# A change to a kernel

A Trainium2 kernel in raw Bass. Each change is traced through the code before it is run; then its result is given, and at the end why.

## The inputs

From the reference program:

~~~python
kernel_name = 'mk_adaln_attn_ffn_d1_seqx_r8_23c13e'
~~~

The reference program's inputs, by name, type and shape:

~~~text
x: float32 [32, 32, 256]
cond_2048: float32 [32, 256]
L0_cond_ada_w: float32 [256, 1536]
L0_cond_ada_b: float32 [1536]
L0_cond_qkv_w: float32 [256, 6144]
L0_cond_qkv_b: float32 [6144]
L0_cond_out_w: float32 [2048, 256]
L0_cond_out_b: float32 [256]
L0_cond_ffn_w1: float32 [256, 1024]
L0_cond_ffn_b1: float32 [1024]
L0_cond_ffn_w2: float32 [1024, 256]
L0_cond_ffn_b2: float32 [256]
L0_attn_Wz: float32 [256, 256]
L0_attn_bz: float32 [256]
L0_attn_Wn: float32 [256, 256]
L0_attn_bn: float32 [256]
L0_cond2_coupling: float32 [256, 256]
L0_cond2_bias: float32 [256]
L0_ffn_Wr: float32 [16, 256]
L0_ffn_br: float32 [16]
L0_ffn_W1: float32 [1024, 256]
L0_ffn_W2: float32 [256, 1024]
~~~

## The kernel

This version passes the check below. Parts that the changes do not touch are left out, as marked.

~~~python
from contextlib import ExitStack
import concourse.bass as bass
from concourse import mybir
ALU = mybir.AluOpType
ACT = mybir.ActivationFunctionType
F32 = mybir.dt.float32
F16 = mybir.dt.float16
BF16 = mybir.dt.bfloat16
AX_X = mybir.AxisListType.X
P = 128
B, T, D = 32, 32, 256
N = B * T
KB = D // P
H, DH = 16, 128
QUAD = 4
NQUAD = H // QUAD
HALF = N // 2
NH = N // HALF
G = N // P
NB4 = P // T
MLP = 4 * D
MB = MLP // P
NBLK, TOPK = 16, 4
LN_EPS = 1e-6
SCALE = float(DH) ** -0.5
DT, EPSILON, ALPHA, BETA, CLAMP = 0.01, 0.08, 0.7, 0.8, 20.0
# ... lines 27 to 32 stand in the diff
                  ("bz", KB), ("bn", KB), ("c2_b", KB)):
    VEC[_name] = (_at, _at + _n)
    _at += _n
NVEC = _at
SHIFT1, SCALE1, GATE1, SHIFT2, SCALE2, GATE2 = range(6)
NBANK = 5
# ... lines 39 to 43 left out
CSCALE = 64.0
SPLIT_ORDER = [("qk", 0), ("v", 0), ("v", 1), ("qk", 1), ("qk", 2), ("o", 0), ("o", 1), ("qk", 3)]
WSCALE = 16.0
def build(nc, xT, condT, ada_w, vecs, br, wqk, wv, wo, ffn_w1, ffn_w2, wzT, wnT, coupT, wrT, w1T, w2T, out):
    with ExitStack() as ctx:
        def sb(name, shape, dt=F32):
            return ctx.enter_context(nc.sbuf_tensor(name, shape, dt))
        def sem(name):
            return ctx.enter_context(nc.semaphore(name))
        bank = [ctx.enter_context(nc.psum_tensor(f"bank{i}", [P, 512], F32)) for i in range(NBANK)]
        score = ctx.enter_context(nc.psum_tensor("score", [P, 2, 512], F32))
        spare = ctx.enter_context(nc.psum_tensor("spare", [P, 512], F32))
        x_sb = sb("x_sb", [P, KB, N])
        cond_sb = sb("cond_sb", [P, KB, B])
        adaw_sb = sb("adaw_sb", [P, KB, 6 * D])
# ... lines 59 to 64 left out
        f2_sb = sb("f2_sb", [P, MB, D])
# ... lines 66 to 70 left out
        wr_sb = sb("wr_sb", [P, KB, NBLK])
        w1_sb = sb("w1_sb", [P, KB, MLP])
        w2_sb = sb("w2_sb", [P, MB, D])
# ... lines 74 to 77 left out
        square = sb("square", [P, KB, HALF])
# ... lines 79 to 113 left out
        nneg = square[:, 0]
        tn = sb("tn", [P, HALF])
        npos = sb("npos", [P, HALF])
        za = sb("za", [P, HALF])
# ... lines 118 to 123 stand in the diff
        gelu_of = (npos[:], za[:])
# ... lines 125 to 132 stand in the diff
        q_group = centred[:, 0, 0:KB * P].rearrange("p (k n) -> p k n", k=KB)
        th16 = sb("th16", [P, KB * B], F16)
        th32 = sb("th32", [P, KB * B])
        thlo = sb("thlo", [P, KB * B], F16)
# ... lines 137 to 154 stand in the diff
        mask = sb("mask", [P, G, NBLK], BF16)
        maskx = ao_sb[:].rearrange("p j n -> p (j n)").bitcast(BF16).rearrange("p (g n) -> p g n", g=G)
        osb = x1
        def v_(name, j=None):
            a, b = VEC[name]
            return vec[:, a:b] if j is None else vec[:, a + j:a + j + 1]
# ... lines 161 to 163 left out
        qk_loaded = [sem(f"qk_loaded{j}") for j in range(QUAD)]
# ... lines 165 to 177 left out
        act_step = sem("act_step")
# ... lines 179 to 189 left out
        ptx_ready = sem("ptx_ready")
# ... lines 191 to 199 left out
        mlp_split = sem("mlp_split")
        hid_high_ready = sem("hid_high_ready")
        hid_low_ready = sem("hid_low_ready")
        coup_ready = sem("coup_ready")
# ... lines 204 to 221 stand in the diff
        act_mask_ready = sem("act_mask_ready")
        maskb_ready = sem("maskb_ready")
# ... lines 224 to 226 left out
        gelu_ready = sem("gelu_ready")
# ... lines 228 to 230 left out
        AFTER = NQUAD * USES_PER_PASS
        USE_F1 = [AFTER, AFTER + MB + KB]
        USE_GRU = [AFTER + 2 * MB + KB, AFTER + 2 * (MB + KB) + 2 * KB]
# ... lines 234 to 242 stand in the diff
            return start * (USES_PER_PASS // NBANK) + use // NBANK + 1
        NPAR = USES_PER_PASS // NBANK
        NSPLIT = len(SPLIT_ORDER)
        def split_arrays(kind, part):
            if kind == "qk":
                return wqk_sb[:, part].rearrange("p k w d -> p (k w d)"), wqk_pair[:, part % 2]
            if kind == "v":
                return wv_sb[:, part], wv_pair[:, :, part]
            o = slice(part * QUAD // 2, (part + 1) * QUAD // 2)
            return wo_sb[:, o].rearrange("p j n -> p (j n)"), wo_pair[:, :, o].rearrange("p c j n -> p c (j n)")
        def mlp_arrays(t):
# ... lines 254 to 261 stand in the diff
                self.eng, self.sem, self.n, self.base = eng, semaphore, 0, 0
            def step(self, ins):
                ins.then_inc(self.sem, 1)
                self.n += 1
            def wait(self):
                self.eng.wait_ge(self.sem, self.base + self.n)
        def runs(groups):
            out_runs, first = [], 0
            for n in range(1, len(groups) + 1):
                if n == len(groups) or groups[n] != groups[n - 1] + 1:
                    out_runs.append((groups[first], groups[n - 1] + 1))
                    first = n
# ... lines 274 to 285 left out
        def _(sp):
# ... lines 287 to 293 left out
            for dst, src in ((br_sb, br), (f1_sb, ffn_w1), (f2_sb, ffn_w2), (wz_sb, wzT), (wn_sb, wnT),
                             (coup_sb, coupT), (wr_sb, wrT), (w1_sb, w1T), (w2_sb, w2T)):
                sp.dma_start(dst[:], src).then_inc(late_loaded, 16)
            with sp.Fori(0, NQUAD - 1) as i:
                for t, (kind, part) in enumerate(SPLIT_ORDER):
# ... lines 299 to 301 left out
                    if kind == "qk":
                        sp.dma_start(wqk_sb[:, part],
                                     wqk[bass.ds(i * QUAD + QUAD + part, 1)].rearrange("a p k w d -> (a p) k w d")
                                     ).then_inc(qk_loaded[part], 16)
# ... lines 306 to 308 left out
                    else:
                        sp.dma_start(wo_sb[:], wo[:, bass.ds(i * QUAD + QUAD, QUAD)]).then_inc(o_loaded, 16)
# ... lines 311 to 319 left out
        def _(pool):
# ... lines 321 to 323 left out
            own.wait()
            nc.gpsimd.affine_select(out=ident[:], in_=ident[:], compare_op=ALU.not_equal, fill=1.0, base=0,
# ... lines 326 to 335 stand in the diff
                    kind, part = SPLIT_ORDER[t]
                    loaded = {"qk": qk_loaded[part % QUAD], "v": v_loaded, "o": o_loaded}[kind]
                    w, _ = split_arrays(kind, part)
                    pool.wait_ge(loaded, i * 16 + 16)
                    nc.gpsimd.tensor_tensor(w, w, wscale[:], ALU.mult).then_inc(scaled_ready, 1)
                def split(t):
                    w, pair = split_arrays(*SPLIT_ORDER[t])
                    pool.wait_ge(w_high_ready, i * NSPLIT + t + 1)
                    nc.gpsimd.tensor_tensor(pair[:, 1], w, pair[:, 0], ALU.subtract).then_inc(split_ready, 1)
                def place_low(j):
                    for q in range(NB4):
                        s = slice(q * T, (q + 1) * T)
                        pool.wait_ge(high_placed, i * (QUAD * NB4) + NB4 * j + q + 1)
                        nc.gpsimd.tensor_tensor(ptx[s, 1, :, s], pt[s], ptx[s, 0, :, s], ALU.subtract
                                                ).then_inc(ptx_ready, 1)
                scale(0)
                for t in range(NSPLIT):
# ... lines 353 to 355 left out
                    if t == 3:
                        pool.wait_ge(split_ready, i * NSPLIT + t + 1)
                        place_low(0)
                        pool.wait_ge(ptx_ready, i * (QUAD * NB4) + NB4)
                pool.wait_ge(split_ready, i * NSPLIT + NSPLIT)
                for j in range(1, QUAD):
# ... lines 362 to 368 stand in the diff
                for t in parts:
# ... lines 370 to 405 stand in the diff
            act.dma_start(cond_sb[:], condT).then_inc(small_loaded, 16)
            act.dma_start(adaw_sb[:], ada_w).then_inc(small_loaded, 16)
# ... lines 408 to 419 left out
            def roots(n):
                nc.scalar.activation(rstd[:, n % NH], rstd[:, n % NH], ACT.Exp, scale=-0.5).then_inc(rstd_ready, 1)
            def x1_high(n):
                h = n % NH
                for k in range(KB):
                    s = slice(h * HALF, (h + 1) * HALF)
                    act.wait_ge(normed, n * KB + k + 1)
                    nc.scalar.activation(x1_pair[:, 0, k, s], drive[:, k, s], ACT.Copy).then_inc(x1_high_ready, 1)
# ... lines 428 to 432 left out
            own.wait()
# ... lines 434 to 438 left out
            with act.Fori(0, NQUAD) as i:
                def high(use, dst, bias=None):
                    act.wait_ge(full[bank_of(use)], i * NPAR + count_of(use))
                    src = bank[bank_of(use)][:]
# ... lines 443 to 519 left out
            def mlp_high(t):
                w, high_part, _ = mlp_arrays(t)
                act.wait_ge(mlp_scaled, t + 1)
                nc.scalar.activation(high_part, w, ACT.Copy).then_inc(mlp_high_ready, 1)
# ... lines 524 to 528 left out
            for h in range(NH):
                logs(NH + h)
                own.wait()
# ... lines 532 to 535 left out
            for h in range(NH):
                for m in range(MB):
# ... lines 538 to 542 left out
                    use = USE_F1[h] + m
                    empty(use, gelu_of[n % 2], ACT.Gelu, bias=v_("ffn_b1", m), scale=1.0 / WSCALE)
# ... lines 545 to 560 stand in the diff
                    use = USE_GRU[h] + 2 * ob
                    if n >= 2:
                        act.wait_ge(z_used, n - 1)
                    empty(use, tz_of[n % 2], ACT.Tanh, bias=hb[:, ob:ob + 1], scale=0.5)
                    empty(use + 1, nn_of[n % 2], ACT.Identity, bias=v_("bn", ob))
                    if n:
                        drive_bias(n - 1)
                    act.wait_ge(gate_in, n + 1)
# ... lines 569 to 599 stand in the diff
            last_gelu(0)
            for h, (places, groups) in enumerate(LAST):
                for m in range(MB):
                    n = h * MB + m
                    act.wait_ge(masked, n + 1)
                    nc.scalar.activation(masked_pair[:, places, m, 0], gelu_of[n % 2].rearrange("p (g n) -> p g n", n=P),
                                         ACT.Copy).then_inc(masked_high_ready, 1)
                    if n == 2:
                        last_gelu(1)
                    if n in ACT_EXPANDS_LATE:
                        nc.scalar.activation(*mask_of(ACT_EXPANDS_LATE[n]), ACT.Copy).then_inc(act_mask_ready, 1)
        @block.tensor
        def _(pe):
            def mm(dst, lhsT, rhs, start, stop, **kw):
                return nc.tensor.matmul(dst, lhsT, rhs, start=start, stop=stop, **kw)
            def parts3(dst, a, b):
                return sum3(dst, ((a, b),))
            def sum3(dst, operands, start=True, stop=True):
                for n, (a, b) in enumerate(operands):
                    mm(dst, a[:, 0], b[:, 0], start and n == 0, False)
                    mm(dst, a[:, 0], b[:, 1], False, False)
                    last = mm(dst, a[:, 1], b[:, 0], False, stop and n == len(operands) - 1)
                return last
            def mean_of(src, n):
                h = n % NH
                for k in range(KB):
                    last = mm(score[:, h], ones[:], src[:, k, h * HALF:(h + 1) * HALF], k == 0, k == KB - 1)
                last.then_inc(mean_ready, 1)
            def var_of(n):
                for k in range(KB):
                    pe.wait_ge(square_ready, n * KB + k + 1)
                    last = mm(var_bank(n), ones[:], square_of[n % NH][k], k == 0, k == KB - 1)
# ... lines 632 to 639 left out
            for c in range(6 * KB):
                for k in range(KB):
                    last = mm(bank[0][:, c * B:(c + 1) * B], adaw_sb[:, k, c * P:(c + 1) * P], cond_sb[:, k],
# ... lines 643 to 645 left out
            with pe.Fori(0, NQUAD) as i:
                def fill(use):
# ... lines 648 to 660 left out
                def scores(j):
# ... lines 662 to 665 left out
                    for g in range(G):
                        q, k = (qk_sb[:, j % 2, w, :, g * P:(g + 1) * P] for w in range(2))
                        last = parts3(score[:, g // 4, (g % 4) * P:(g % 4 + 1) * P], q, k)
# ... lines 669 to 729 left out
            def fill(use):
                pe.wait_ge(free[bank_of(use)], count_of(use))
                return bank[bank_of(use)]
            def product(use, weights, rhs, nk):
                dst = fill(use)
                for k in range(nk):
                    last = mm(dst[:], weights(k), rhs(k), k == 0, k == nk - 1)
# ... lines 737 to 743 left out
            def hidden_layer(h):
                pe.wait_ge(x1_ready, NH + h + 1)
                if h == 0:
                    pe.wait_ge(mlp_split, 4)
# ... lines 748 to 752 left out
            def output_layer(h):
                if h == 0:
                    pe.wait_ge(mlp_split, 8)
                dst = [fill(USE_F2[h] + ob) for ob in range(KB)]
                for m in range(MB):
                    pe.wait_ge(hid_low_ready, h * MB + m + 1)
                    for ob in range(KB):
                        s = slice(m * D + ob * P, m * D + (ob + 1) * P)
                        hi, lo = (hid_pair[:, m, c, h * HALF:(h + 1) * HALF] for c in range(2))
                        mm(dst[ob][:], f2_parts[0][:, s], hi, m == 0, False)
                        mm(dst[ob][:], f2_parts[0][:, s], lo, False, False)
                        last = mm(dst[ob][:], f2_parts[1][:, s], hi, False, m == MB - 1)
                        if m == MB - 1:
                            last.then_inc(full[bank_of(USE_F2[h] + ob)], 1)
            def gates(h):
                pe.wait_ge(x3_ready, (h + 1) * KB)
                for ob in range(KB):
                    for w, weights in enumerate((wz_sb, wn_sb)):
                        product(USE_GRU[h] + 2 * ob + w, lambda k: weights[:, k, ob * P:(ob + 1) * P],
                                lambda k: acc[:, k, h * HALF:(h + 1) * HALF], KB)
            hidden_layer(0)
            output_layer(0)
            hidden_layer(1)
# ... lines 776 to 795 stand in the diff
                        for part in parts:
# ... lines 797 to 817 stand in the diff
                places, groups = LAST[h]
                if n == 0:
# ... lines 820 to 824 left out
                for g in range(len(groups)):
                    last = mm(mask_bank(n)[:, g * P:(g + 1) * P], maskx[:, places.start + g, m * P:(m + 1) * P],
                              ident[:], True, True)
                last.then_inc(maskb_ready, 1)
# ... lines 829 to 831 left out
            for h, (places, groups) in enumerate(LAST):
                dst = [fill(USE_G2[h] + ob) for ob in range(KB)]
                for k in range(MB):
                    pe.wait_ge(h_ready, h * MB + k + 1)
                    for ob in range(KB):
                        s = slice(k * D + ob * P, k * D + (ob + 1) * P)
                        hi, lo = (masked_pair[:, places, k, c] for c in range(2))
                        mm(dst[ob][:], w2_pair[:, 0, s], hi, k == 0, False)
                        mm(dst[ob][:], w2_pair[:, 0, s], lo, False, False)
                        last = mm(dst[ob][:], w2_pair[:, 1, s], hi, False, k == MB - 1)
                        if k == MB - 1:
                            last.then_inc(full[bank_of(USE_G2[h] + ob)], 1)
# ... lines 844 to 847 left out
        def _(dve):
# ... lines 849 to 854 left out
            def mod(c, k, h):
                nb = HALF // T
# ... lines 857 to 877 left out
            def modulate(n, shift, scale, dst, apart=False):
# ... lines 879 to 884 left out
                for k in range(KB):
                    last = V.tensor_tensor(tok(dst[:, k, s]), tok(dst[:, k, s]), mod(shift, k, h), ALU.add)
# ... lines 887 to 925 left out
                def low(use, hi, lo, bias=None):
                    pairs[0] += 1
                    dve.wait_ge(high_ready, i * PAIRS + pairs[0])
                    if bias is None:
                        ins = V.tensor_tensor(lo, bank[bank_of(use)][:], hi, ALU.subtract)
                    else:
                        ins = V.scalar_tensor_tensor(lo, bank[bank_of(use)][:], bias, hi, ALU.add, ALU.subtract)
                    ins.then_inc(free[bank_of(use)], 1)
# ... lines 934 to 1014 left out
            def hidden_lows(h):
                for m in range(MB):
                    n = h * MB + m
                    hi, lo = (hid_pair[:, m, c, h * HALF:(h + 1) * HALF] for c in range(2))
# ... lines 1019 to 1022 left out
            def residual(h):
                s = slice(h * HALF, (h + 1) * HALF)
                for ob in range(KB):
# ... lines 1026 to 1031 left out
                    V.tensor_tensor(acc[:, ob, s], acc[:, ob, s], tmp, ALU.add).then_inc(x3_ready, 1)
            def min_gru(h):
                s = slice(h * HALF, (h + 1) * HALF)
                for ob in range(KB):
# ... lines 1036 to 1049 left out
                    own.wait()
                    own.step(V.scalar_tensor_tensor(npos[:], tn[:], 0.5, npos[:], ALU.mult, ALU.add))
                    own.wait()
                    own.step(V.tensor_tensor(zb, zb, npos[:], ALU.mult))
                    own.wait()
                    a0, b0 = tok(za[:])[:, :, 0:1], tok(zb)[:, :, 0:1]
                    own.step(V.scalar_tensor_tensor(b0, a0, 0.5, b0, ALU.mult, ALU.add))
                    own.wait()
                    own.step(V.memset(a0, 0.0))
                    own.wait()
                    own.step(V.tensor_tensor_scan(npos[:], za[:], zb, 0.0, ALU.mult, ALU.add))
# ... lines 1061 to 1068 stand in the diff
            own.step(V.tensor_scalar(coup_rest[:], coup_sb[:], CSCALE, None, ALU.mult))
            own.wait()
            own.step(V.tensor_copy(coup_parts[0][:], coup_rest[:]))
            own.wait()
            own.step(V.tensor_tensor(coup_parts[1][:], coup_rest[:], coup_parts[0][:], ALU.subtract))
            own.wait()
            V.tensor_scalar(hb[:], v_("bz"), 0.5, None, ALU.mult).then_inc(coup_ready, 1)
            bias2 = sq[:].rearrange("p (k b) -> p k b", k=KB)
            own.step(V.tensor_tensor(bias2, ada[:, GATE2], v_("ffn_b2").unsqueeze(2).broadcast_to([P, KB, B]), ALU.mult))
            own.wait()
            for k in range(KB):
                own.step(V.tensor_tensor(tok(acc[:, k]), tok(acc[:, k]),
                                         bias2[:, k].unsqueeze(2).broadcast_to([P, B, T]), ALU.add))
            own.wait()
            residual(0)
            hidden_lows(1)
            dve.wait_ge(hid_low_ready, NH * MB)
            min_gru(0)
# ... lines 1087 to 1101 stand in the diff
                    own.step(ins)
                    return own.n
# ... lines 1104 to 1172 stand in the diff
            own.wait()
            for g in range(G):
                own.step(V.max(top8[:, g], lg[:, g]))
            own.wait()
            for g in range(G):
                own.step(V.match_replace(lgr[:, g], top8[:, g], lg[:, g], -BIG))
            own.wait()
            V.tensor_scalar(mask[:], lgr[:, :, 0:NBLK], -BIG, None, ALU.is_equal).then_inc(chosen, 1)
# ... lines 1181 to 1183 left out
            for h, (places, groups) in enumerate(LAST):
                if G - 1 in groups:
                    dve.wait_ge(gelu_ready, 2)
                def low_part(m):
                    n = h * MB + m
                    dve.wait_ge(masked_high_ready, n + 1)
                    V.tensor_tensor(masked_pair[:, places, m, 1], gelu_of[n % 2].rearrange("p (g n) -> p g n", n=P),
                                    masked_pair[:, places, m, 0], ALU.subtract).then_inc(h_ready, 1)
# ... lines 1192 to 1201 left out
            for h, (places, groups) in enumerate(LAST):
                for ob in range(KB):
                    use = USE_G2[h] + ob
                    wait_full(use)
                    at = 0
# ... lines 1207 to 1213 left out
def kernel(**inputs):
# ... lines 1215 to 1218 left out
    def rows(w, *shape):
# ... lines 1220 to 1251 left out
~~~

## The check

Each version is built for the chip and then run in the instruction-level simulator with its race detector on. The run must end, and the outputs must be finite and agree with the reference within bounds. A version can fail by a data race, a semaphore race, a deadlock, NaN or inf, wrong values, a read of memory that it has not written, or a refusal by the build. The simulator fills memory that was never written with NaN and refuses most reads of bytes that still belong to an earlier tile. The race detector takes semaphore waits and drains, with what follows from them, as order. Queue order serves between TensorE's matmuls and transposes, except in the row-tile case below; on another engine it does not order a compute instruction's write after an earlier compute instruction's read, whatever the distance. It also counts as data races, when nothing orders them, two engines on one PSUM bank and 32-partition quadrant, reads included; two matmuls from different row tiles of one tiling mode into one bank and quadrant; and two Pool instructions in which different Q7 cores both read or both write the same 16 partitions, the cores being counted from each operand's start partition. A wait on an engine's compute instruction covers its earlier compute instructions. Most reads of SBUF or PSUM bytes last written under another tensor's name are refused, padding included.

## Change 1, to the kernel above

~~~diff
--- before.py
+++ after.py
@@ -27,6 +27,17 @@
 UNROLL = 4
 STAGE_H = (0.5 * DT, 0.5 * DT, DT, DT / 6.0)
 BIG = 3.0e38
+PSHIFT = ALPHA / BETA
+def recovery_rows():
+    rows = [[1.0, 0.0, 0.0, 0.0, 0.0]]
+    def slope(s):
+        row = [-EPSILON * BETA * c for c in rows[s]]
+        row[s + 1] += EPSILON
+        return row
+    for s in range(3):
+        rows.append([a + STAGE_H[s] * b for a, b in zip(rows[0], slope(s))])
+    rows.append([(-a + b + 2.0 * c + d) / 3.0 + STAGE_H[3] * e for a, b, c, d, e in zip(*rows, slope(3))])
+    return rows
 VEC = {}
 _at = 0
 for _name, _n in (("ada_b", 12), ("q_b", H), ("k_b", H), ("v_b", H), ("out_b", KB), ("ffn_b1", MB), ("ffn_b2", KB),
@@ -118,6 +129,7 @@
         zb = square[:, 1]
         f1_pair = wqk_sb[:].rearrange("p j k w d -> p (j k w d)").bitcast(F16).rearrange("p (c n) -> p c n", c=2)
         f2_parts = (wv_sb[:].rearrange("p k n -> p (k n)").bitcast(F16), wo_sb[:].rearrange("p j n -> p (j n)").bitcast(F16))
+        w1_pair = f2_sb[:].rearrange("p m n -> p (m n)").bitcast(F16).rearrange("p (c n) -> p c n", c=2)
         w2_pair = f1_sb[:].rearrange("p k n -> p (k n)").bitcast(F16).rearrange("p (c n) -> p c n", c=2)
         masked_pair = big[:, :].bitcast(F16).rearrange("p (s m c n) -> p s m c n", s=G, m=MB, c=2)
         hid_pair = big[:, :].bitcast(F16).rearrange("p (m c n) -> p m c n", m=MB, c=2)
@@ -125,8 +137,12 @@
         centred_of = ((centred[:, 0], centred[:, 1]), (nn_[:], tn[:]))
         square_of = ((square[:, 0], square[:, 1]), (npos[:], za[:]))
         drive = sb("drive", [P, KB, N])
-        dbias = sb("dbias", [P, T, KB * B])
-        qp = sb("qp", [P, 4, 2 * KB * B])
+        drive_pair = sb("drive_pair", [P, 2, T, KB * B], F16)
+        c2_shifted = sb("c2_shifted", [P, KB])
+        scaled_eye = sb("scaled_eye", [P, P], F16)
+        qs = sb("qs", [P, 4, KB * B])
+        ps = sb("ps", [P, KB * B])
+        pscaled = sb("pscaled", [P, 5, KB * B])
         padded = adaw_sb[:].rearrange("p k n -> p (k n)")[:, 0:KB * (T + UNROLL) * B].rearrange(
             "p (k t b) -> p k t b", k=KB, t=T + UNROLL)
         trace = padded[:, :, UNROLL - 1:]
@@ -137,18 +153,11 @@
         sq = sb("sq", [P, KB * B])
         cub = sb("cub", [P, KB * B])
         base = sb("base", [P, KB * B])
-        qd = sb("qd", [P, 2, KB * B])
-        pc = sb("pc", [P, 3, KB * B])
-        pfac = sb("pfac", [P, 6, KB * B])
-        pterm = sb("pterm", [P, 2, KB * B])
-        bp = sb("bp", [P, KB * B])
-        lin = sb("lin", [P, 2, KB * B])
-        lin4 = sb("lin4", [P, KB * B])
-        d6 = sb("d6", [P, KB * B])
-        comb = sb("comb", [P, KB * B])
+        lin = sb("lin", [P, 3, KB * B])
         pacc = sb("pacc", [P, KB * B])
-        pend = sb("pend", [P, KB * B])
         qn = sb("qn", [P, KB * B])
+        q_high = sb("q_high", [P, KB, P], F16)
+        q_low = sb("q_low", [P, KB, P], F16)
         lg = sb("lg", [P, G, NBLK + TOPK])
         top8 = sb("top8", [P, G, 8])
         lgr = sb("lgr", [P, G, NBLK + TOPK])
@@ -204,18 +213,21 @@
         x3_ready = sem("x3_ready")
         gate_in = sem("gate_in")
         z_used = sem("z_used")
-        dbias_ready = sem("dbias_ready")
+        drive_high = sem("drive_high")
+        drive_low = sem("drive_low")
+        eye_ready = sem("eye_ready")
         tn_ready = sem("tn_ready")
         q_ready = sem("q_ready")
         clip_ready = sem("clip_ready")
-        pacc_ready = sem("pacc_ready")
+        p_scaled = sem("p_scaled")
+        q_high_ready = sem("q_high_ready")
+        q_low_ready = sem("q_low_ready")
         trace_done = sem("trace_done")
         th16_ready = sem("th16_ready")
         th32_ready = sem("th32_ready")
         lo_ready = sem("lo_ready")
         coupled = sem("coupled")
         p_ready = sem("p_ready")
-        bp_ready = sem("bp_ready")
         logits_ready = sem("logits_ready")
         chosen = sem("chosen")
         mask_ready = sem("mask_ready")
@@ -234,9 +246,10 @@
         USE_F2 = [AFTER + MB, AFTER + 2 * MB + KB + 2 * KB]
         USE_G2 = [AFTER + 2 * (MB + KB) + 2 * KB * NH + KB * h for h in range(NH)]
         LAST = [(slice(G // 2, G), list(range(G // 2 - 1, G - 1))), (slice(0, G // 2), [G - 1, *range(G // 2 - 1)])]
-        FIRST_HIDDEN = 4
-        GELU_AT = (9, 13)
-        LOGITS_AT = 14
+        HIDDEN_AT = {n: range(5 * (n - 4), 5 * (n - 3)) for n in range(4, 10)} | {
+            n: range(30 + 6 * (n - 10), 36 + 6 * (n - 10)) for n in range(10, 13)}
+        GELU_AT = (10, 14)
+        LOGITS_FROM, LOGITS_AT = 3, 6
         def bank_of(use):
             return use % NBANK
         def count_of(use, start=0):
@@ -254,8 +267,9 @@
             f, t = t // 4, t % 4
             s = slice(t * 512, (t + 1) * 512)
             w = (f1_sb[:].rearrange("p k n -> p (k n)"), f2_sb[:].rearrange("p m n -> p (m n)"),
-                 w2_sb[:].rearrange("p m n -> p (m n)"))[f][:, s]
-            hi, lo = ((f1_pair[:, 0], f1_pair[:, 1]), f2_parts, (w2_pair[:, 0], w2_pair[:, 1]))[f]
+                 w2_sb[:].rearrange("p m n -> p (m n)"), w1_sb[:].rearrange("p k n -> p (k n)"))[f][:, s]
+            hi, lo = ((f1_pair[:, 0], f1_pair[:, 1]), f2_parts, (w2_pair[:, 0], w2_pair[:, 1]),
+                      (w1_pair[:, 0], w1_pair[:, 1]))[f]
             return w, hi[:, s], lo[:, s]
         class Own:
             def __init__(self, eng, semaphore):
@@ -326,10 +340,10 @@
                                     pattern=[[-1, P]], channel_multiplier=1).then_inc(ident_ready, 1)
             own.step(nc.gpsimd.memset(ptx[:], 0.0))
             own.step(nc.gpsimd.memset(wscale[:], WSCALE))
-            for s, f in enumerate((*(-BETA * h * EPSILON for h in STAGE_H[0:3]), 2.0,
-                                   1.0 - 3.0 * BETA * STAGE_H[3] * EPSILON, 1.0 / 3.0)):
-                own.step(nc.gpsimd.memset(pfac[:, s], f))
-            own.wait()
+            own.step(nc.gpsimd.memset(scaled_eye[:], 0.0))
+            own.wait()
+            nc.gpsimd.affine_select(out=scaled_eye[:], in_=scaled_eye[:], compare_op=ALU.not_equal, fill=CSCALE, base=0,
+                                    pattern=[[-1, P]], channel_multiplier=1).then_inc(eye_ready, 1)
             nc.gpsimd.drain().then_inc(ptx_cleared, 1)
             with pool.Fori(0, NQUAD) as i:
                 def scale(t):
@@ -362,7 +376,7 @@
                     place_low(j)
                 pool.wait_ge(ptx_ready, i * (QUAD * NB4) + QUAD * NB4)
             pool.wait_ge(late_loaded, 9 * 16)
-            for parts in (range(0, 8), range(8, 12)):
+            for parts in (range(0, 8), range(8, 16)):
                 for t in parts:
                     w, _, _ = mlp_arrays(t)
                     nc.gpsimd.tensor_tensor(w, w, wscale[:], ALU.mult).then_inc(mlp_scaled, 1)
@@ -370,36 +384,7 @@
                     w, high_part, low_part = mlp_arrays(t)
                     pool.wait_ge(mlp_high_ready, t + 1)
                     nc.gpsimd.tensor_tensor(low_part, w, high_part, ALU.subtract).then_inc(mlp_split, 1)
-            pool.wait_ge(mlp_split, 12)
-            pool.wait_ge(ptx_ready, NQUAD * QUAD * NB4)
-            start = own.n
-            gt = nc.gpsimd.tensor_tensor
-            with pool.Fori(0, T // UNROLL) as i:
-                own.n, own.base = 0, i * (11 * UNROLL) + start
-                def p_(s):
-                    return qp[:, s, KB * B:]
-                for u, s in ((u, s) for u in range(UNROLL) for s in range(4)):
-                    pool.wait_ge(p_ready, i * (4 * UNROLL) + 4 * u + s + 1)
-                    if s < 3:
-                        own.step(gt(bp[:], p_(s), pfac[:, s], ALU.mult))
-                        if s == 0:
-                            own.step(nc.gpsimd.tensor_scalar(pc[:, 0], p_(0), STAGE_H[0] * EPSILON * ALPHA, None, ALU.add))
-                        own.wait()
-                        gt(bp[:], bp[:], pc[:, s // 2], ALU.add).then_inc(bp_ready, 1)
-                    if s == 0:
-                        own.step(nc.gpsimd.tensor_scalar(pc[:, 1], p_(0), STAGE_H[2] * EPSILON * ALPHA, None, ALU.add))
-                        own.step(nc.gpsimd.tensor_scalar(pc[:, 2], p_(0), -3.0 * STAGE_H[3] * EPSILON * ALPHA, None,
-                                                         ALU.add))
-                    if s == 1:
-                        own.step(gt(pacc[:], p_(1), pc[:, 2], ALU.subtract))
-                    if s >= 2:
-                        own.step(gt(pterm[:, s - 2], p_(s), pfac[:, s + 1], ALU.mult))
-                        own.wait()
-                        own.step(gt(pacc[:], pacc[:], pterm[:, s - 2], ALU.add))
-                    if s == 3:
-                        own.wait()
-                        gt(pacc[:], pacc[:], pfac[:, 5], ALU.mult).then_inc(pacc_ready, 1)
-                assert own.n == 11 * UNROLL, own.n
+            pool.wait_ge(mlp_split, 16)
         @block.scalar
         def _(act):
             own = Own(act, act_step)
@@ -545,16 +530,16 @@
                     act.wait_ge(free[bank_of(use)], count_of(use) + 1)
                     nc.scalar.activation(hid_pair[:, m, 0, h * HALF:(h + 1) * HALF], gelu_of[n % 2], ACT.Copy
                                          ).then_inc(hid_high_ready, 1)
-            for t in range(8, 12):
+            for t in range(8, 16):
                 mlp_high(t)
             act.wait_ge(coup_ready, 1)
             def drive_bias(n):
                 h, ob = n // KB, n % KB
                 nb = B // NH
                 act.wait_ge(z_used, n + 1)
-                nc.scalar.activation(dbias[:, :, ob * B + h * nb:ob * B + (h + 1) * nb],
+                nc.scalar.activation(drive_pair[:, 0, :, ob * B + h * nb:ob * B + (h + 1) * nb],
                                      drive[:, ob, h * HALF:(h + 1) * HALF].rearrange("p (b t) -> p t b", t=T),
-                                     ACT.Identity, bias=v_("c2_b", ob)).then_inc(dbias_ready, 1)
+                                     ACT.Identity, bias=c2_shifted[:, ob:ob + 1]).then_inc(drive_high, 1)
             n = 0
             for h in range(NH):
                 for ob in range(KB):
@@ -569,31 +554,53 @@
                     nc.scalar.activation(tn[:], nneg, ACT.Tanh, scale=0.5).then_inc(tn_ready, 1)
                     n += 1
             drive_bias(n - 1)
+            ROWS = recovery_rows()
+            PSCALE = [-h * row[0] for h, row in zip(STAGE_H, ROWS)] + [ROWS[4][0]]
+            def scale_p(j):
+                nc.scalar.activation(pscaled[:, j], ps[:], ACT.Copy, scale=PSCALE[j]).then_inc(p_scaled, 1)
+            start = own.n
+            act.wait_ge(p_ready, 1)
+            scale_p(0)
+            scale_p(1)
             with act.Fori(0, T // UNROLL) as i:
                 for u, s in ((u, s) for u in range(UNROLL) for s in range(4)):
-                    act.wait_ge(q_ready, i * (4 * UNROLL) + 4 * u + s + 1)
-                    src = qp[:, s, 0:KB * B] if s else qn[:]
+                    n = 4 * u + s
+                    act.wait_ge(q_ready, i * (4 * UNROLL) + n + 1)
+                    src = qs[:, s] if s else qn[:]
                     nc.scalar.activation(th16[:], src, ACT.Tanh).then_inc(th16_ready, 1)
                     nc.scalar.activation(th32[:], src, ACT.Tanh).then_inc(th32_ready, 1)
+                    if s == 0:
+                        for j in range(2, 5):
+                            scale_p(j)
                     if s == 1:
                         nc.scalar.activation(
                             padded[:, :, bass.ds(i * UNROLL + u + UNROLL - 1, 1), :].rearrange("p k a b -> p (k a) b"),
-                            qp[:, 0, 0:KB * B].rearrange("p (k b) -> p k b", k=KB), ACT.Copy).then_inc(trace_done, 1)
-                    if (u, s) == (0, 3):
-                        nc.scalar.activation(q_group.rearrange("p k (t b) -> p k t b", b=B),
-                                             padded[:, :, bass.ds(i * UNROLL, UNROLL), :], ACT.Copy)
-                    if 4 * u + s == LOGITS_AT:
+                            qs[:, 0].rearrange("p (k b) -> p k b", k=KB), ACT.Copy).then_inc(trace_done, 1)
+                    if n == 2:
+                        own.step(nc.scalar.activation(q_group.rearrange("p k (t b) -> p k t b", b=B),
+                                                      padded[:, :, bass.ds(i * UNROLL, UNROLL), :], ACT.Copy))
+                    if n == 3:
+                        act.wait_ge(act_step, start + i + 1)
+                        nc.scalar.activation(q_high[:], q_group, ACT.Copy).then_inc(q_high_ready, 1)
+                    if s == 3:
+                        act.wait_ge(p_ready, i * UNROLL + u + 2)
+                        scale_p(0)
+                        scale_p(1)
+                    if n == LOGITS_AT:
                         nc.scalar.activation(lg[:, bass.ds(i, 1), 0:NBLK].rearrange("p a c -> p (a c)"),
-                                             score[:, 1, 0:NBLK], ACT.Copy)
-                    if 4 * u + s in GELU_AT:
-                        half = GELU_AT.index(4 * u + s)
+                                             spare[:, 0:NBLK], ACT.Copy)
+                    if n in GELU_AT:
+                        half = GELU_AT.index(n)
                         nc.scalar.activation(
                             hid_of[:, bass.ds(i, 1), half * 4:(half + 1) * 4].rearrange("p a m n -> p (a m n)"),
-                            bank[half][:], ACT.Gelu)
+                            bank[half][:], ACT.Gelu, scale=1.0 / WSCALE)
+            act.wait_ge(trace_done, T + 1)
+            nc.scalar.activation(q_high[:].rearrange("p k (t b) -> p k t b", b=B), trace[:, :, T - UNROLL + 1:],
+                                 ACT.Copy).then_inc(q_high_ready, 1)
             def last_gelu(half):
                 act.wait_ge(hidden_ready, half + 1)
                 nc.scalar.activation(hid_of[:, 0, half * 4:(half + 1) * 4].rearrange("p m n -> p (m n)"), bank[half][:],
-                                     ACT.Gelu).then_inc(gelu_ready, 1)
+                                     ACT.Gelu, scale=1.0 / WSCALE).then_inc(gelu_ready, 1)
             act.wait_ge(chosen, 1)
             for g in ACT_EXPANDS:
                 nc.scalar.activation(*mask_of(g), ACT.Copy).then_inc(act_mask_ready, 1)
@@ -776,20 +783,24 @@
             gates(0)
             output_layer(1)
             gates(1)
-            def hidden(m, q):
-                for k in range(KB):
-                    last = mm(bank[m // 4][:, m % 4 * P:(m % 4 + 1) * P], w1_sb[:, k, m * P:(m + 1) * P], q[:, k],
-                              k == 0, k == KB - 1)
-                return last
-            def logits(q):
-                for k in range(KB):
-                    last = mm(score[:, 1, 0:NBLK], q[:, k], wr_sb[:, k], k == 0, k == KB - 1)
-                return last
+            def hidden(part):
+                m, k, c = part // 6, part % 6 // 3, part % 3
+                w = w1_pair[:, c // 2, k * MLP + m * P:k * MLP + (m + 1) * P]
+                return mm(bank[m // 4][:, m % 4 * P:(m % 4 + 1) * P], w, (q_low if c == 1 else q_high)[:, k],
+                          part % 6 == 0, part % 6 == 5)
+            def logits(q, k):
+                return mm(spare[:, 0:NBLK], q[:, k], wr_sb[:, k], k == 0, k == KB - 1)
+            pe.wait_ge(mlp_split, 16)
+            pe.wait_ge(eye_ready, 1)
+            pe.wait_ge(drive_low, KB * NH)
             with pe.Fori(0, T // UNROLL) as i:
                 for n in range(4 * UNROLL):
-                    dst = score[:, 0]
+                    dst = score[:, n % 2]
+                    for c in range(2):
+                        mm(dst[:, 0:KB * B], scaled_eye[:],
+                           drive_pair[:, c, bass.ds(i * UNROLL + n // 4, 1)].rearrange("p a n -> p (a n)"), c == 0, False,
+                           skip_group_check=True)
                     pe.wait_ge(th16_ready, i * (4 * UNROLL) + n + 1)
-                    first = True
                     for parts, src, ready in ((coup_parts, th16, None), (coup_parts[0:1], thlo, lo_ready)):
                         if ready is not None:
                             pe.wait_ge(ready, i * (4 * UNROLL) + n + 1)
@@ -797,21 +808,24 @@
                             for ob in range(KB):
                                 for k in range(KB):
                                     last = mm(dst[:, ob * B:(ob + 1) * B], part[:, k, ob * P:(ob + 1) * P],
-                                              src[:, k * B:(k + 1) * B], first, False, skip_group_check=True)
-                                    first = False
+                                              src[:, k * B:(k + 1) * B], False, False, skip_group_check=True)
                     last.then_inc(coupled, 1)
-                    m = n - FIRST_HIDDEN
-                    if 0 <= m < MB:
-                        hidden(m, q_group)
-                    if m == MB:
-                        logits(q_group)
+                    if n in (LOGITS_FROM, LOGITS_FROM + 1):
+                        logits(q_group, n - LOGITS_FROM)
+                    if n in HIDDEN_AT:
+                        if n == min(HIDDEN_AT):
+                            pe.wait_ge(q_low_ready, i + 1)
+                        for part in HIDDEN_AT[n]:
+                            hidden(part)
             flat = trace.rearrange("p k t b -> p k (t b)")[:, :, B:]
             pe.wait_ge(trace_done, T + 1)
-            logits(flat[:, :, N - P:]).then_inc(logits_ready, 1)
+            logits(flat[:, :, N - P:], 0)
+            logits(flat[:, :, N - P:], 1).then_inc(logits_ready, 1)
             def last_hidden(half):
-                for m in range(4 * half, 4 * half + 4):
-                    last = hidden(m, flat[:, :, N - P:])
+                for part in range(24 * half, 24 * half + 24):
+                    last = hidden(part)
                 last.then_inc(hidden_ready, 1)
+            pe.wait_ge(q_low_ready, T // UNROLL + 1)
             last_hidden(0)
             def masks(h, m):
                 n = h * MB + m
@@ -1061,8 +1075,19 @@
                     own.wait()
                     V.tensor_tensor(drive[:, ob, s], x_sb[:, ob, s], npos[:], ALU.add).then_inc(z_used, 1)
                     dve.wait_ge(z_used, n + 1)
+                    if n:
+                        drive_lows(n - 1)
+            def drive_lows(n):
+                h, ob = n // KB, n % KB
+                at = slice(ob * B + h * (B // NH), ob * B + (h + 1) * (B // NH))
+                dve.wait_ge(drive_high, n + 1)
+                V.scalar_tensor_tensor(drive_pair[:, 1, :, at],
+                                       drive[:, ob, h * HALF:(h + 1) * HALF].rearrange("p (b t) -> p t b", t=T),
+                                       c2_shifted[:, ob:ob + 1], drive_pair[:, 0, :, at], ALU.add, ALU.subtract
+                                       ).then_inc(drive_low, 1)
             own.step(V.memset(padded[:, :, 0:UNROLL - 1], 0.0))
-            V.tensor_copy(qp[:, 0, KB * B:], cond_sb[:].rearrange("p k b -> p (k b)")).then_inc(p_ready, 1)
+            V.tensor_scalar(ps[:], cond_sb[:].rearrange("p k b -> p (k b)"), PSHIFT, None, ALU.subtract).then_inc(p_ready, 1)
+            own.step(V.tensor_scalar(c2_shifted[:], v_("c2_b"), PSHIFT, None, ALU.subtract))
             own.wait()
             hidden_lows(0)
             dve.wait_ge(late_loaded, 9 * 16)
@@ -1087,15 +1112,14 @@
             residual(1)
             min_gru(1)
             V.tensor_copy(qn[:], cond_sb[:].rearrange("p k b -> p (k b)")).then_inc(q_ready, 1)
-            dve.wait_ge(p_ready, 1)
+            drive_lows(KB * NH - 1)
             dve.wait_ge(q_ready, 1)
-            dve.wait_ge(dbias_ready, KB * NH)
             H1, H2, H6 = STAGE_H[0], STAGE_H[2], STAGE_H[3]
+            ROWS = recovery_rows()
             RK = 23
             start = own.n
             stt = V.scalar_tensor_tensor
-            w64 = KB * B
-            q_, p_ = (lambda s: qp[:, s, 0:w64]), (lambda s: qp[:, s, w64:])
+            q_ = lambda s: qs[:, s]
             with dve.Fori(0, T // UNROLL) as i:
                 own.n, own.base = 0, i * (UNROLL * RK) + start
                 def mark(ins):
@@ -1104,69 +1128,79 @@
                 def wait_for(n):
                     dve.wait_ge(dve_step, own.base + n)
                 for u in range(UNROLL):
-                    t4, t3 = i * (4 * UNROLL) + 4 * u, i * (3 * UNROLL) + 3 * u
-                    d_t = dbias[:, bass.ds(i * UNROLL + u, 1)].rearrange("p a c -> p (a c)")
-                    V.tensor_scalar(q_(0), qn[:], CLAMP, -CLAMP, ALU.min, ALU.max).then_inc(clip_ready, 1)
-                    dve.wait_ge(clip_ready, i * UNROLL + u + 1)
-                    for s in range(4):
-                        hs = STAGE_H[s]
-                        if s == 1:
-                            lined = mark(stt(lin[:, 1], p_(1), -H1, qd[:, 0], ALU.mult, ALU.add))
-                        if s == 2:
-                            wait_for(behind)
-                            lined = mark(stt(lin[:, 0], p_(2), -H2, qd[:, 1], ALU.mult, ALU.add))
-                        if s == 3:
-                            wait_for(behind)
-                            lined4 = mark(stt(lin4[:], comb[:], 1.0 / 3.0, d6[:], ALU.mult, ALU.add))
-                        if s:
-                            dve.wait_ge(q_ready, t4 + s + 1)
-                        if s == 0:
-                            lined = mark(stt(qd[:, 0], d_t, H1, q_(0), ALU.mult, ALU.add))
-                        squared = mark(V.tensor_tensor(sq[:], q_(s), q_(s), ALU.mult))
-                        if s == 0:
-                            wait_for(lined)
-                            lined = mark(stt(lin[:, 0], p_(0), -H1, qd[:, 0], ALU.mult, ALU.add))
-                        if s in (1, 2):
-                            dve.wait_ge(bp_ready, t3 + s + 1)
-                            stt(p_(s + 1), q_(s), hs * EPSILON, bp[:], ALU.mult, ALU.add).then_inc(p_ready, 1)
-                        if s == 3:
-                            wait_for(lined4)
-                            lined = mark(stt(lin[:, 1], p_(3), -H6, lin4[:], ALU.mult, ALU.add))
-                            dve.wait_ge(pacc_ready, i * UNROLL + u + 1)
-                            pended = mark(stt(pend[:], q_(3), H6 * EPSILON, pacc[:], ALU.mult, ALU.add))
+                    t4, t5 = i * (4 * UNROLL) + 4 * u, i * (5 * UNROLL) + 5 * u
+                    def square(s):
+                        return mark(V.tensor_tensor(sq[:], q_(s), q_(s), ALU.mult))
+                    def cube(s, squared, own_q):
+                        wait_for(squared)
+                        return mark(stt(cub[:], sq[:], -3.0 - 3.0 * own_q / STAGE_H[s], q_(s), ALU.add, ALU.mult))
+                    def low(s):
                         dve.wait_ge(th32_ready, t4 + s + 1)
                         V.tensor_tensor(thlo[:], th32[:], th16[:], ALU.subtract).then_inc(lo_ready, 1)
-                        wait_for(squared)
-                        cubed = mark(stt(cub[:], sq[:], -3.0 if s < 3 else -3.0 - 1.0 / hs, q_(s), ALU.add, ALU.mult))
-                        if s == 0:
-                            dve.wait_ge(bp_ready, t3 + 1)
-                            stt(p_(1), q_(0), hs * EPSILON, bp[:], ALU.mult, ALU.add).then_inc(p_ready, 1)
-                        if s == 1:
-                            differed = mark(V.tensor_tensor(comb[:], q_(1), q_(0), ALU.subtract))
-                        if s == 2:
-                            wait_for(differed)
-                            mark(stt(comb[:], q_(2), 2.0, comb[:], ALU.mult, ALU.add))
-                        if s == 3:
-                            wait_for(pended)
-                            V.tensor_scalar(p_(0), pend[:], CLAMP, -CLAMP, ALU.min, ALU.max).then_inc(p_ready, 1)
+                    def based(s, cubed, linear):
                         wait_for(cubed)
-                        based = mark(stt(base[:], cub[:], -hs / 3.0, lin[:, s % 2], ALU.mult, ALU.add))
-                        if s == 1:
-                            behind = mark(stt(qd[:, 1], d_t, H2, q_(0), ALU.mult, ALU.add))
-                        if s == 2:
-                            behind = mark(V.tensor_scalar(d6[:], d_t, H6, None, ALU.mult))
-                        dve.wait_ge(p_ready, t4 + s + 2)
-                        wait_for(based)
+                        return mark(stt(base[:], cub[:], -STAGE_H[s] / 3.0, linear, ALU.mult, ALU.add))
+                    def stage(s, n):
+                        wait_for(n)
                         dve.wait_ge(coupled, t4 + s + 1)
-                        stt(q_(s + 1) if s < 3 else qn[:], score[:, 0, 0:w64], hs / CSCALE, base[:], ALU.mult, ALU.add
-                            ).then_inc(q_ready, 1)
-                    dve.wait_ge(q_ready, t4 + 5)
+                        stt(q_(s + 1) if s < 3 else qn[:], score[:, s % 2, 0:KB * B], STAGE_H[s] / CSCALE, base[:],
+                            ALU.mult, ALU.add).then_inc(q_ready, 1)
+                        dve.wait_ge(q_ready, t4 + s + 2)
+                    clipped = mark(V.tensor_scalar(q_(0), qn[:], CLAMP, -CLAMP, ALU.min, ALU.max))
+                    wait_for(clipped)
+                    squared = square(0)
+                    dve.wait_ge(p_scaled, t5 + 2)
+                    lined2 = mark(stt(lin[:, 0], q_(0), 1.0 - H1 * ROWS[1][1], pscaled[:, 1], ALU.mult, ALU.add))
+                    cubed = cube(0, squared, 1.0)
+                    low(0)
+                    dve.wait_ge(p_scaled, t5 + 3)
+                    lined3 = mark(stt(lin[:, 1], q_(0), 1.0 - H2 * ROWS[2][1], pscaled[:, 2], ALU.mult, ALU.add))
+                    stage(0, based(0, cubed, pscaled[:, 0]))
+                    dve.wait_ge(p_scaled, t5 + 4)
+                    lined4 = mark(stt(lin[:, 2], q_(0), -1.0 / 3.0 - H6 * ROWS[3][1], pscaled[:, 3], ALU.mult, ALU.add))
+                    squared = square(1)
+                    wait_for(lined3)
+                    lined3 = mark(stt(lin[:, 1], q_(1), -H2 * ROWS[2][2], lin[:, 1], ALU.mult, ALU.add))
+                    cubed = cube(1, squared, 0.0)
+                    low(1)
+                    wait_for(lined4)
+                    lined4 = mark(stt(lin[:, 2], q_(1), 1.0 / 3.0 - H6 * ROWS[3][2], lin[:, 2], ALU.mult, ALU.add))
+                    wait_for(lined2)
+                    stage(1, based(1, cubed, lin[:, 0]))
+                    dve.wait_ge(p_scaled, t5 + 5)
+                    summed = mark(stt(pacc[:], q_(0), ROWS[4][1], pscaled[:, 4], ALU.mult, ALU.add))
+                    squared = square(2)
+                    wait_for(lined4)
+                    lined4 = mark(stt(lin[:, 2], q_(2), 2.0 / 3.0 - H6 * ROWS[3][3], lin[:, 2], ALU.mult, ALU.add))
+                    cubed = cube(2, squared, 0.0)
+                    low(2)
+                    wait_for(summed)
+                    summed = mark(stt(pacc[:], q_(1), ROWS[4][2], pacc[:], ALU.mult, ALU.add))
+                    wait_for(lined3)
+                    stage(2, based(2, cubed, lin[:, 1]))
+                    wait_for(summed)
+                    summed = mark(stt(pacc[:], q_(2), ROWS[4][3], pacc[:], ALU.mult, ALU.add))
+                    squared = square(3)
+                    wait_for(summed)
+                    summed = mark(stt(pacc[:], q_(3), ROWS[4][4], pacc[:], ALU.mult, ALU.add))
+                    cubed = cube(3, squared, 1.0 / 3.0)
+                    low(3)
+                    wait_for(summed)
+                    V.tensor_scalar(ps[:], pacc[:], CLAMP - PSHIFT, -CLAMP - PSHIFT, ALU.min, ALU.max).then_inc(p_ready, 1)
+                    wait_for(lined4)
+                    stage(3, based(3, cubed, lin[:, 2]))
+                    if u == 0:
+                        dve.wait_ge(q_high_ready, i + 1)
+                        V.tensor_tensor(q_low[:], q_group, q_high[:], ALU.subtract).then_inc(q_low_ready, 1)
                 assert own.n == RK * UNROLL, own.n
             own.n, own.base = start + T * RK, 0
             V.tensor_scalar(trace[:, :, T], qn[:].rearrange("p (k b) -> p k b", k=KB), CLAMP, -CLAMP, ALU.min,
                             ALU.max).then_inc(trace_done, 1)
+            dve.wait_ge(q_high_ready, T // UNROLL + 1)
+            V.tensor_tensor(q_low[:].rearrange("p k (t b) -> p k t b", b=B), trace[:, :, T - UNROLL + 1:],
+                            q_high[:].rearrange("p k (t b) -> p k t b", b=B), ALU.subtract).then_inc(q_low_ready, 1)
             dve.wait_ge(logits_ready, 1)
-            own.step(V.tensor_copy(lg[:, 0, 0:NBLK], score[:, 1, 0:NBLK]))
+            own.step(V.tensor_copy(lg[:, 0, 0:NBLK], spare[:, 0:NBLK]))
             own.wait()
             own.step(V.tensor_tensor(lg[:, :, 0:NBLK], lg[:, :, 0:NBLK],
                                      br_sb[:].unsqueeze(1).broadcast_to([P, G, NBLK]), ALU.add))
~~~

### Trace

1. Hunks in order.
 - `PSHIFT`, `recovery_rows()`: linear rows for p at each stage.
 - `w1_pair` is laid over `f2_sb`. `drive_pair`, `c2_shifted`, `scaled_eye`, `qs`, `ps`, `pscaled`, `q_high`, `q_low` and a three-row `lin` replace `dbias`, `qp`, `qd`, `pc`, `pfac`, `pterm`, `bp`, `lin4`, `d6`, `comb`, `pend`.
 - Semaphores `drive_high`, `drive_low`, `eye_ready`, `p_scaled`, `q_high_ready`, `q_low_ready` come in; `dbias_ready`, `pacc_ready`, `bp_ready` go.
 - `HIDDEN_AT`, `GELU_AT`, `LOGITS_FROM` and `LOGITS_AT` give a new schedule; `mlp_arrays` covers t = 12..15.
 - Pool builds `scaled_eye`, splits w1, and loses the p loop.
 - ACT scales p, writes `q_group` at n = 2 instead of (0, 3), and writes `q_high`.
 - PE adds drive through the identity, alternates score banks, and puts logits in `spare`.
 - DVE has a rewritten stage sequence, `drive_lows` and `q_low`.

2. Space. Removed bytes per partition: 8192 + 2048 + 512 + 768 + 1536 + 512 + 256 + 512 + 4·256 = 15360. Added: 8192 + 8 + 256 + 1024 + 256 + 1280 + 768 + 512 + 512 = 12808. The kernel shrinks.

3. Does `w1_pair` overwrite live `f2_sb` bytes? f2_sb holds 2048 fp32, which is two halves of 2048 fp16, matching w1. ACT's `mlp_high(12)` waits `mlp_scaled` >= 13. Pool issues that scale after its subtracts for t = 4..7, which waited on ACT's `mlp_high_ready`. So ACT's reads and Pool's reads of f2 are both behind. Pool's low write at t = 12 waits `mlp_high_ready` >= 13, which follows Pool's own later scale. Only `mlp_split` 16 lets PE read. Ordered.

4. Pool eye: memset, `own.wait()`, `affine_select` with `eye_ready`; PE waits `eye_ready` 1. The diagonal is 64, so the bank holds 64·(drive + c2_shifted), and `STAGE_H[s] / CSCALE` undoes it.

5. Algebra. Row 1 is p0 + h·slope(0), and so on; row 4 is (−p0 + p1 + 2p2 + p3)/3 + H6·slope(3), the RK4 sum. With p' = p − ALPHA/BETA the drive loses PSHIFT, which `c2_shifted` does. Stage 0: `cube(0, squared, 1.0)` times −h/3 gives q0 + h(q0 − q0³/3), plus `pscaled[:, 0]` = −h·p'. Stage 3: weights −1/3, 1/3, 2/3 on q0, q1, q2, with 1/3 on q3 from the cube. The clamp is shifted by PSHIFT on both sides. Values agree.

6. DVE marks per u: clip 1, square 2, lined2 3, cube 4, lined3 5, based 6, lined4 7, square 8, lined3 9, cube 10, lined4 11, based 12, summed 13, square 14, lined4 15, cube 16, summed 17, based 18, summed 19, square 20, summed 21, cube 22, based 23. This equals `RK = 23`, so the assert holds. In-place `lin` and `pacc` updates each follow a `wait_for`.

7. p handshake. `p_scaled` starts at 2; s = 0 brings 3, 4, 5; s = 3 brings 6, 7. DVE waits t5+2..t5+5, with t5 = 5 at the next u, needing 7: met. ACT waits `p_ready` u+2 at s = 3, after th32, which is all DVE's `low(3)` needs before it writes `ps`. No cycle. The `ps` write follows `p_scaled` t5+5, so ACT's reads are finished.

8. Drive. In `min_gru`, n = 1 calls `drive_lows(0)`, waiting `drive_high` 1. ACT runs `drive_bias(0)` in its n = 1 trip before `gate_in`, so it is available. The last call waits 4, and ACT issues `drive_bias(3)` after the loop. PE waits `drive_low` 4, which also covers earlier ACT and DVE uses of the banks.

9. Can the early identity matmul hit a score bank being read? At n = 2 it writes bank 0, which DVE read in stage 0. PE had waited th16 >= 2 in stage 1; that needed `q_ready` >= 2, the result of stage 0. At n = 15 the same relation gives stage 13. DVE may read bank (n−1)%2 meanwhile, a different bank. The first mm sets the bits on columns 0..63 and the rest accumulate.

10. Hidden parts: n = 4..9 gives 0..29, and 10, 11, 12 give 30..47. Bank 0 ends at n = 8 and is read at ACT n = 10, where `q_ready` 11 follows PE stage 9. Bank 1 ends at n = 12 and is read at 14. Logits at n = 3, 4 in `spare` are read at 6 after coupled 6. No bank overlap.

11. ACT's `q_group` copy. At n = 1 ACT issues th16, th32, then the copy into `padded[..., i*4+3]` with `trace_done`. At n = 2 it waits `q_ready` i·16+3, issues th16 and th32, then
 `own.step(nc.scalar.activation(q_group..., padded[:, :, bass.ds(i * UNROLL, UNROLL), :], ACT.Copy))`.
 For i = 0 this reads padded 0..3, index 3 being the one just written; for i = 7 it reads 28..31, with 31 just written. What says the write has finished? `q_ready` 3 comes from DVE stage 1, which waited `coupled` 2 and th32 2. PE's second `coupled` needed th16 2 and `lo_ready` 2. All of these trace back to ACT's th16 and th32 at n = 1, which are issued before the padded copy. DVE's `p_scaled` t5+4 belongs to s = 0. No ACT wait on `trace_done` stands in the loop.

12. The old place, (0, 3), waited `q_ready` 4. That needs coupled 3, hence th16 of n = 2, issued after the padded copy and so covering it. Moving the read one stage earlier removed that chain. Queue order is not a stated order here: the Trainium skill's VectorE page reports a stale same-engine read even through a ScalarE accumulator output. Two activations lie between, which may hide the effect in values, but neither is a semaphore wait. The same diff waits on `act_step` for the equal-distance `q_group` to `q_high` read at n = 3.

13. Remaining: DVE waits `q_high_ready` i+1 before `q_low`, and PE waits `q_low_ready` i+1 at n = 4; neither depends on the other's later work. After the loop, `trace_done` 33, `q_high_ready` 9 and `q_low_ready` 9 all match, and trace 29..32 is the last group. Whether `start = own.n` equals the real `act_step` count depends on left-out lines.

14. Weighing: values, space, counts and liveness close. The unclosed access is ACT's read of `padded` at n = 2 against its own write at n = 1, met in the first trip and in every later one. The forecast is a data race; the doubt left is whether the detector accepts a same-queue read after two intervening activations.

Verdict before the run: it fails with a data race (chance of passing: 27 in 100).

### Result

The version failed with a data race.

~~~text
RaceCondition: Single-core race (core 0)
READ(adaw_sb) without proper synchronization with prior op WRITE(adaw_sb) which is Activation instruction #410, but this READ is only synchronized with Activation instructions through #409.
Prior Instruction I-749 : ACT Activation out=[dt.float32@adaw_sb_set:R[Activation_tmp_747][[3072, 128], [1152, 2], [1, 32]]] in=[dt.float32@qs_set:[[256, 128], [1, 64]], 0, 1, 0] func=ActivationFunctionType.Copy  update:S[trace_done]++1
Current Instruction I-761 : ACT Activation out=[dt.float32@centred_set:[[1024, 128], [1, 256]]] in=[dt.float32@adaw_sb_set:R[Activation_tmp_759][[3072, 128], [1152, 2], [1, 128]], 0, 1, 0] func=ActivationFunctionType.Copy  update:S[act_step]++1
~~~

## Trying a fix

Steps 11 and 12 found this. Write #410, the Copy into `padded` (view of `adaw_sb`) updating `trace_done`, precedes the n = 2 read of 256 columns into `q_group` (view of `centred`), synchronized only through #409. The copy's own count, `i * UNROLL + 1`, must be awaited.

~~~diff
--- before.py
+++ after.py
@@ -578,4 +578,5 @@
                             qs[:, 0].rearrange("p (k b) -> p k b", k=KB), ACT.Copy).then_inc(trace_done, 1)
                     if n == 2:
+                        act.wait_ge(trace_done, i * UNROLL + 1)
                         own.step(nc.scalar.activation(q_group.rearrange("p k (t b) -> p k t b", b=B),
                                                       padded[:, :, bass.ds(i * UNROLL, UNROLL), :], ACT.Copy))
~~~

Each trip adds four to `trace_done`, and the n = 1 copy adds one more before n = 2, so the wait is met by work already issued and cannot deadlock. The DVE increment comes only after the loop. No space and no step count changes. The doubt left is a second fault behind the first, chiefly whether `start` matches the true `act_step` count at n = 3, which likely rests on left-out lines. Chance of passing: 84 in 100.

The patched version passed the check.

The run confirms that ordering the `q_group` read behind the `n == 1` copy was enough to pass, and the check reported no second fault behind it. The patched version was not run on a chip. The patch cures the fault: it waits for exactly the count that the producing copy completes.

## Why change 1 failed

The rule comes from the stated check and the message: ACT queue order does not order a read after an earlier write of the same engine. Before the change the read stood at `(u, s) == (0, 3)`, where `q_ready` i·16+4 needed the `n == 2` tanh, issued after the padded copy, and so covered it.

Chip harm is unclear. The Trainium skill's VectorE page measures stale same-engine reads between consecutive ops, a ScalarE accumulator case included, and finds that one intervening DVE op removes the DVE hazard. Here two tanh activations intervene on ACT.

The trace in hindsight. The forecast was right. Step 11 decided it, following `q_ready` 3 back to the `n == 1` tanh pair and finding no `trace_done` wait. Step 12 explained why the old place was covered.

The result settles the doubt in step 14: the detector does not accept the queue order despite two activations between. Step 13 left `start = own.n` resting on left-out lines; the patched version passed with that line unchanged, so it did not fail the check.

To carry over. When a change moves a read of bytes that the same engine wrote, on an engine other than TensorE, trace the waits now in front of the read back to the last instruction of that engine they cover. The producing write must be that instruction or an earlier one, however many instructions lie between the write and the read; otherwise the read needs a wait that covers the write, or an explicit drain between the two.
